# A change to a kernel

A Trainium2 kernel in Tile for eight cores. Each change is traced through the code before it is run; then its result is given, and at the end why.

## The inputs

From the reference program:

~~~python
kernel_name = 'mk_early_fusion_d1_tok_img768_r4_b1e296'
~~~

The reference program's inputs, by name, type and shape, before any split over the cores:

~~~text
x: bfloat16 [16, 64, 64, 3]
txt: bfloat16 [16, 128, 192]
L0_tok_gamma: bfloat16 [3840]
L0_tok_beta: bfloat16 [3840]
L0_tok_W: bfloat16 [3840, 192]
L0_tok_b: bfloat16 [192]
L0_attn_w_attn: bfloat16 [192, 576]
L0_attn_b_attn: bfloat16 [576]
L0_attn_w_proj: bfloat16 [192, 192]
L0_attn_b_proj: bfloat16 [192]
L0_ffn_router_w: bfloat16 [8, 192]
L0_ffn_w1: bfloat16 [8, 192, 768]
L0_ffn_w2: bfloat16 [8, 768, 192]
~~~

## The kernel

This version passes the check below. Parts that the changes do not touch are left out, as marked.

~~~python
from concourse import mybir, bass
from concourse.masks import make_identity
from concourse.replica_groups import PhysicalAddress, get_dma_mask_from_physical, logical_to_physical_core_id
BF = mybir.dt.bfloat16
F32 = mybir.dt.float32
ALU = mybir.AluOpType
ACTF = mybir.ActivationFunctionType
AX = mybir.AxisListType
SH = ("core_a", "core_b", "hbm")
def input_shard_spec():
    return {"x": (SH, None, None, None), "txt": (SH, None, None)}
def kernel(tc, ins, outs):
    nc = tc.nc
    V, A, G, PE, SP = nc.vector, nc.scalar, nc.gpsimd, nc.tensor, nc.sync
    x, txt = ins["x"], ins["txt"]
    out = outs[0]
    with (
        tc.sbuf_pool(name="const", bufs=1) as cp,
        tc.sbuf_pool(name="wt", bufs=1) as wp,
        tc.sbuf_pool(name="work", bufs=1) as sp,
        tc.sbuf_pool(name="small", bufs=4) as sm,
        tc.psum_pool(name="ps", bufs=1) as pp,
    ):
        def psum(tag, shape, bufs, dt=F32):
            return pp.tile(shape, dt, name=tag, tag=tag, bufs=bufs)
        FRONT = tc.manual_schedule(engines={mybir.EngineType.PE, mybir.EngineType.DVE, mybir.EngineType.Activation, mybir.EngineType.Pool, mybir.EngineType.SP})
        FRONT.__enter__()
        T = sp.tile([32, 18, 54], BF, name="T")
        Wt = wp.tile([128, 2, 15, 192], BF, name="Wt")
# ... lines 30 to 41 left out
        G.dma_start(out=T[4:32, 0, 3:51], in_=xr[0:7, 15].rearrange("a (j f) -> a j f", j=4))
        G.dma_start(out=T[0:28, 17, 3:51], in_=xr[1:8, 0].rearrange("a (j f) -> a j f", j=4))
        idf = cp.tile([128, 128], F32, name="idf")
        make_identity(nc, idf[:])
        gT = cp.tile([128, 2, 15], BF, name="gT")
        bT = cp.tile([128, 2, 15], BF, name="bT")
        G.dma_start(out=gT[:], in_=ins["L0_tok_gamma"].rearrange("(h p s) -> p h s", h=2, p=128))
        G.dma_start(out=bT[:], in_=ins["L0_tok_beta"].rearrange("(h p s) -> p h s", h=2, p=128))
        ht = sp.tile([128, 2, 192], BF, name="ht")
        SP.dma_start(out=ht[:].rearrange("p i d -> p (i d)"), in_=txt.rearrange("b (q i) d -> (b q) (i d)", i=2))
        SP.dma_start(out=Wt[:, 0, 8:15], in_=Wv[:, 0, 8:15])
        wz = cp.tile([128, 512], BF, name="wz")
        V.memset(wz[:], 0.0)
        pTs = [psum("S", [128, 2, 512], 2) for _ in range(2)]
        def warm(cols, pw=None):
            if pw is None:
                pw = psum("m", [128, 512], 2)
            while cols > 0:
                n = min(cols, 512)
                PE.matmul(out=pw[:, 0:n], lhsT=wz[:, 0:128], rhs=wz[:, 0:n], start=True, stop=True)
                cols -= n
        pw0 = psum("O", [128, 512], 1)
        warm(512 * 10, pw0)
        wa = wp.tile([128, 576], BF, name="wa")
        wb = wp.tile([65, 576], BF, name="wb")
        tokb = cp.tile([1, 192], BF, name="tokb")
# ... lines 68 to 73 left out
        wpj = wp.tile([128, 3, 192], BF, name="wpj")
        rw = cp.tile([8, 192], BF, name="rw")
        w1a = wp.tile([128, 8, 768], BF, name="w1a")
        w1b = wp.tile([128, 8, 384], BF, name="w1b")
        w2 = wp.tile([128, 8, 6, 192], BF, name="w2")
        V.memset(wpj[:], 0.0)
        cw = cp.tile([32, 18, 18, 3], BF, name="cw")
        V.memset(cw[:], 1.0)
        V.memset(cw[:, 1:17, 1:17, :], 4.0)
        eps = cp.tile([128, 3], F32, name="eps")
# ... lines 84 to 86 left out
        xB = sp.tile([65, 2, 160], BF, name="xB")
        V.memset(xB[64:65], 1.0)
        xiB = sp.tile([65, 4, 32], BF, name="xiB")
        V.memset(xiB[64:65], 1.0)
        ones1 = cp.tile([1, 32], BF, name="ones1")
# ... lines 92 to 94 left out
        idb = cp.tile([128, 128], BF, name="idb")
        V.tensor_copy(out=idb[:], in_=idf[:])
        seam = cp.tile([32, 2], F32, name="seam")
        for u in range(2):
            V.tensor_reduce(out=seam[:, u : u + 1], in_=idf[0:32, 0:32].rearrange("p (b i j) -> p b i j", b=2, i=4)[:, :, 1 - u : 4 - u, :], axis=AX.XYZ, op=ALU.add)
        Tn = sp.tile([32, 3, 18, 48], BF, name="Tn")
        V.tensor_copy(out=Tn[:, 1, 1:17], in_=T[:, 1:17, 3:51])
        V.tensor_copy(out=Tn[:, 0, 1:17], in_=T[:, 1:17, 0:48])
        A.copy(out=Tn[:, 2, 1:17], in_=T[:, 1:17, 6:54])
        for u in range(2):
            V.tensor_scalar(out=T[:, 17 * u], in0=T[:, 17 * u], scalar1=seam[:, u : u + 1], scalar2=None, op0=ALU.mult)
        V.tensor_copy(out=Tn[:, 1, 0:18:17], in_=T[:, 0:18:17, 3:51])
        Tw = sp.tile([32, 972], F32, name="Tw")
        Tq = sp.tile([32, 972], F32, name="Tq")
        s1 = sm.tile([32, 1], F32, name="s1")
        s2 = sm.tile([32, 1], F32, name="s2")
        Tf = T[:].rearrange("p a b -> p (a b)")
        G.tensor_tensor(out=Tw[:], in0=Tf, in1=cw[:].rearrange("p a b c -> p (a b c)"), op=ALU.mult)
        gb = cp.tile([128, 30, 2, 16], BF, name="gb")
        G.tensor_copy(out=gb[:, :, 0], in_=gT[:].rearrange("p h s -> p (h s)").unsqueeze(2).to_broadcast([128, 30, 16]))
        G.tensor_copy(out=gb[:, :, 1], in_=bT[:].rearrange("p h s -> p (h s)").unsqueeze(2).to_broadcast([128, 30, 16]))
        DYX = [(1, 1), (1, 0), (1, 2), (0, 1), (2, 1)]
        ORD = [0, 1, 2, 3, 4]
# ... lines 118 to 124 left out
        def norm_stats(h, P, mv):
            st = sm.tile([128, 6], F32, name="st")
            V.bn_stats(out=st[:P], in_=h)
            V.bn_aggr(out=mv, in_=st[:P])
        def rstd(rs, var, P, k):
            ln = sm.tile([128, 3], F32, name="ln")
            n = var.shape[1]
            A.activation(out=ln[:P, 0:n], in_=var, func=ACTF.Ln, bias=eps[:P, k : k + 1])
            A.activation(out=rs, in_=ln[:P, 0:n], func=ACTF.Exp, scale=-0.5)
        def normed(o, h, mean, rs):
            V.tensor_scalar(out=o, in0=h, scalar1=mean, scalar2=rs, op0=ALU.subtract, op1=ALU.mult)
        xA = sp.tile([128, 2, 160], BF, name="xA")
        mvt = sm.tile([128, 2, 2], F32, name="mvt")
        rst_ = sm.tile([128, 2], F32, name="rst_")
# ... lines 139 to 141 left out
        tokT = sp.tile([128, 2, 15, 32], BF, name="tokT")
        def tok_evac(h):
            V.tensor_tensor(out=tokT[:, h], in0=pTs[h][:, 0].bitcast(BF)[:, 0:480].rearrange("p (k t) -> p k t", k=15), in1=gT[:, h, :].unsqueeze(2).to_broadcast([128, 15, 32]), op=ALU.mult)
        pbt = psum("Z", [128, 512], 1)
        def tok_const(h):
            for n in range(15 * h, 15 * h + 15):
                j = n % 4
                PE.matmul(out=pbt[32 * j : 32 * j + 32, 0:192], lhsT=gb[:, n].rearrange("p a b -> p (a b)"), rhs=Wt[:, h, n % 15], start=n < 4, stop=n >= 26, tile_position=(0, 32 * j))
        def tok_mm(h):
            for n in range(15 * h, 15 * h + 15):
                j = n % 4
                PE.matmul(out=pk[32 * j : 32 * j + 32, 0:192], lhsT=tokT[:, h, n % 15], rhs=Wt[:, h, n % 15], start=n < 4, stop=n >= 26, tile_position=(0, 32 * j))
        tok_evac(0)
        xns = []
        for i in range(2):
            xn = sm.tile([128, 192], BF, name="xn")
# ... lines 158 to 160 left out
        S4 = cp.tile([128, 32], BF, name="S4")
# ... lines 162 to 166 left out
        wqa = wp.tile([128, 2, 12, 2, 16], BF, name="wqa")
        wqb = wp.tile([65, 2, 12, 2, 16], BF, name="wqb")
# ... lines 169 to 178 left out
        qT = sp.tile([128, 3, 288], BF, name="qT")
        kT = sp.tile([128, 3, 256], BF, name="kT")
        def qk(pq, t, g, rhsA, rhsB):
            PE.matmul(out=pq, lhsT=wqa[:, t, 4 * g : 4 * g + 4].rearrange("p h u d -> p (h u d)"), rhs=rhsA, start=True, stop=False)
            PE.matmul(out=pq, lhsT=wqb[:, t, 4 * g : 4 * g + 4].rearrange("p h u d -> p (h u d)"), rhs=rhsB, start=False, stop=True)
        def text_qk(g, t, e=None):
            pq = psum("m", [128, 512], 2)
            qk(pq[:, 0:256], t, g, xA[:, :, 0:128], xB[:, :, 0:128])
            dst = (qT, kT)[t][:, g, 0:256]
            A.copy(out=dst, in_=pq[:, 0:256])
        junk = sp.tile([32, 972], BF, name="junk")
        A.activation(out=junk[:], in_=Tw[:], func=ACTF.Identity, scale=-1.0 / 3840.0, accum_out=s1[:])
# ... lines 191 to 193 left out
        V.scalar_tensor_tensor(out=Tq[:], in0=Tw[:], scalar=-1.0 / 3840.0, in1=Tf, op0=ALU.mult, op1=ALU.mult, accum_out=s2[:])
        tok_const(1)
        betw = sp.tile([128, 192], BF, name="betw")
        A.copy(out=betw[:], in_=pbt[:, 0:192])
        def text_v(b):
            pv = psum("m", [128, 512], 2)
            PE.matmul(out=pv[:, 0:192], lhsT=xA[:, b, 0:128], rhs=wa[:, 384:576], start=True, stop=False)
            PE.matmul(out=pv[:, 0:192], lhsT=xB[:, b, 0:128], rhs=wb[:, 384:576], start=False, stop=True)
            return pv
        def v_evac(b, pv):
            V.tensor_copy(out=vt[:, b, :, 0:16], in_=pv[:, 0:192].rearrange("p (h d) -> p h d", h=12))
        Pt = sp.tile([128, 2, 4, 3, 128], BF, name="Pt")
# ... lines 206 to 220 left out
        var = sm.tile([32, 1], F32, name="var")
        V.scalar_tensor_tensor(out=var[:], in0=s1[:], scalar=s1[:], in1=s2[:], op0=ALU.mult, op1=ALU.add)
        V.tensor_scalar(out=var[:], in0=var[:], scalar1=-1.0, scalar2=0.0, op0=ALU.mult, op1=ALU.max)
        rsx = sm.tile([32, 1], F32, name="rsx")
        tok_mm(1)
        tokp = sp.tile([128, 192], BF, name="tokp")
        A.copy(out=tokp[:], in_=pk[:, 0:192])
        lnx = sm.tile([32, 1], F32, name="lnx")
        A.activation(out=lnx[:], in_=var[:], func=ACTF.Ln, bias=eps[:32, 1:2])
        pc = psum("Z", [128, 512], 1)
        PE.matmul(out=pc[0:32, 0:192], lhsT=S4[:, 0:1].to_broadcast([128, 32]), rhs=betw[:], start=True, stop=True)
        PE.matmul(out=pc[0:32, 192:384], lhsT=S4[:, 16:17].to_broadcast([128, 32]), rhs=betw[:], start=True, stop=False)
        PE.matmul(out=pc[0:32, 192:384], lhsT=ones1[:], rhs=tokb[:], start=False, stop=True)
        gbs = sp.tile([32, 384], F32, name="gbs")
        A.copy(out=gbs[:], in_=pc[0:32, 0:384])
        pi = psum("O", [128, 512], 1)
        PE.matmul(out=pi[0:32, 0:192], lhsT=S4[:], rhs=tokp[:], start=True, stop=True)
        A.activation(out=rsx[:], in_=lnx[:], func=ACTF.Exp, scale=-0.5)
# ... lines 239 to 242 left out
        hx = sp.tile([32, 192], F32, name="hx")
        V.scalar_tensor_tensor(out=hx[:], in0=gbs[:, 0:192], scalar=s1[:], in1=pi[0:32, 0:192], op0=ALU.mult, op1=ALU.add)
        hi = sp.tile([32, 192], F32, name="hi")
        V.scalar_tensor_tensor(out=hi[:], in0=hx[:], scalar=rsx[:], in1=gbs[:, 192:384], op0=ALU.mult, op1=ALU.add)
        text_qk(2, 0)
        text_qk(2, 1)
        mvi = sm.tile([32, 2], F32, name="mvi")
        rsi = sm.tile([32, 1], F32, name="rsi")
# ... lines 251 to 266 left out
        hi2 = sp.tile([128, 2, 192], BF, name="hi2")
        G.memset(hi2[32:64], 0.0)
        G.memset(hi2[64:128], 0.0)
        vt = sp.tile([128, 2, 12, 32], BF, name="vt")
        G.memset(vt[:, :, :, 16:32], 1.0)
        on32 = cp.tile([128, 128], BF, name="on32")
        G.memset(on32[:], 1.0)
        onbd = cp.tile([128, 4, 32], BF, name="onbd")
        vbd = sp.tile([128, 3, 4, 32], BF, name="vbd")
        kbd = sp.tile([128, 3, 4, 32], BF, name="kbd")
        qbd = sp.tile([128, 3, 4, 32], BF, name="qbd")
        imgb = cp.tile([128, 2], F32, name="imgb")
        V.tensor_reduce(out=imgb[:], in_=idf[:].rearrange("p (j b m) -> p b j m", j=4, b=2), axis=AX.XY, op=ALU.add)
        V.tensor_scalar(out=imgb[:], in0=imgb[:], scalar1=1e6, scalar2=-1000010.0, op0=ALU.mult, op1=ALU.add)
        bm = cp.tile([128, 2, 4], F32, name="bm")
        V.tensor_reduce(out=bm[:, 0], in_=idf[:].rearrange("p (j m) -> p j m", j=4), axis=AX.X, op=ALU.add)
        V.tensor_reduce(out=bm[:, 1], in_=idf[:].rearrange("p (j m) -> p j m", j=4)[:, :, 0:16], axis=AX.X, op=ALU.add)
        G.tensor_copy(out=onbd[:], in_=bm[:, 0].unsqueeze(2).to_broadcast([128, 4, 32]))
        G.tensor_copy(out=vbd[:, :, :, 16:32], in_=bm[:, 0].unsqueeze(1).unsqueeze(3).to_broadcast([128, 3, 4, 16]))
        xni = sm.tile([32, 192], BF, name="xni")
        normed(xni[:], hi[:], mvi[:, 0:1], rsi[:])
# ... lines 288 to 296 left out
        xiA = sp.tile([128, 4, 32], BF, name="xiA")
        rwA = cp.tile([128, 8], BF, name="rwA")
        rwB = cp.tile([128, 8], BF, name="rwB")
        G.memset(rwB[0:64], 0.0)
        pt = psum("Z", [128, 2, 128], 1, BF)
        PE.transpose(out=pt[:, 0, 0:32], in_=xni[:, 0:128], identity=idb[0:32, 0:32])
        PE.transpose(out=pt[0:64, 1, 0:32], in_=xni[:, 128:192], identity=idb[0:32, 0:32])
        V.tensor_copy(out=xiA[:], in_=pt[:, 0, 0:32].unsqueeze(1).to_broadcast([128, 4, 32]))
        V.tensor_copy(out=xiB[0:64], in_=pt[0:64, 1, 0:32].unsqueeze(1).to_broadcast([64, 4, 32]))
        v_evac(1, pvs[1])
        warm(256, pwO)
        text_s(1, 0)
        pqi = psum("O", [128, 512], 1)
        for t in (1, 0):
            for g in range(3):
                o = 96 * t + 32 * g
                qk(pqi[:, o : o + 32], t, g, xiA[:, 0], xiB[:, 0])
        V.tensor_tensor(out=qbd[:], in0=pqi[:, 0:96].rearrange("p (g s) -> p g s", g=3).unsqueeze(2).to_broadcast([128, 3, 4, 32]), in1=bm[:, 1].unsqueeze(1).unsqueeze(3).to_broadcast([128, 3, 4, 32]), op=ALU.mult)
        V.tensor_tensor(out=kbd[:], in0=pqi[:, 96:192].rearrange("p (g s) -> p g s", g=3).unsqueeze(2).to_broadcast([128, 3, 4, 32]), in1=bm[:, 1].unsqueeze(1).unsqueeze(3).to_broadcast([128, 3, 4, 32]), op=ALU.mult)
        V.tensor_copy(out=qT[:, :, 256:288], in_=pqi[:, 0:96].rearrange("p (g s) -> p g s", g=3))
        pvi = psum("Z", [128, 512], 1)
        PE.matmul(out=pvi[:, 0:192], lhsT=xiA[:].rearrange("p j t -> p (j t)"), rhs=wa[:, 384:576], start=True, stop=False)
        PE.matmul(out=pvi[:, 0:192], lhsT=xiB[:].rearrange("p j t -> p (j t)"), rhs=wb[:, 384:576], start=False, stop=True)
        V.tensor_tensor(out=vbd[:, :, :, 0:16], in0=pvi[:, 0:192].rearrange("p (g j d) -> p g j d", g=3, j=4), in1=bm[:, 0].unsqueeze(1).unsqueeze(3).to_broadcast([128, 3, 4, 16]), op=ALU.mult)
        text_s(1, 1)
        warm(384)
        pOs, pZs = [None] * 2, [None] * 2
        def text_pv(b):
            pOs[b] = pO = psum("S", [128, 2, 512], 2)[:, 0]
            for g in range(3):
                for j in range(4):
                    PE.matmul(out=pO[32 * j : 32 * j + 32, 128 * g : 128 * g + 128], lhsT=vt[:, b, 4 * g + j], rhs=Pt[:, b, j, g], start=g == 0, stop=False, tile_position=(0, 32 * j))
        def text_z(b):
            pZs[b] = pZ = psum("Zm"[b], [128, 512], 1 + b)
            for j in range(4):
                PE.matmul(out=pZ[32 * j : 32 * j + 32, 0:384], lhsT=on32[:, 0:32], rhs=Pt[:, b, j].rearrange("p g s -> p (g s)"), start=True, stop=False, tile_position=(0, 32 * j))
        Pq = sp.tile([128, 2, 3, 4, 16], BF, name="Pq")
        Pi = sp.tile([128, 2, 432], BF, name="Pi")
        psq = psum("m", [128, 512], 2)
        for b in range(2):
            for g in range(3):
                o = 192 * b + 64 * g
                PE.matmul(out=psq[:, o : o + 64], lhsT=kT[:, g, b * 128 : b * 128 + 128], rhs=qbd[:, g, :, 16 * b : 16 * b + 16], start=True, stop=True)
        text_pv(0)
        psis = []
        for b in range(2):
            psi = psum("mO"[b], [128, 512], 2 - b)
            psis.append(psi)
            for g in range(3):
                PE.matmul(out=psi[:, 128 * g : 128 * g + 128], lhsT=kbd[:, g].rearrange("p j s -> p (j s)"), rhs=qT[:, g, b * 128 : b * 128 + 128], start=True, stop=True)
            for g in range(3):
                PE.matmul(out=psi[:, 384 + 16 * g : 400 + 16 * g], lhsT=kbd[:, g].rearrange("p j s -> p (j s)"), rhs=qT[:, g, 256 + 16 * b : 272 + 16 * b], start=True, stop=True)
        A.activation(out=Pq[:].rearrange("p b g j t -> p (b g j t)"), in_=psq[:, 0:384], func=ACTF.Exp, scale=0.25, bias=eps[:, 2:3])
        for b in range(2):
            A.activation(out=Pi[:, b], in_=psis[b][:, 0:432], func=ACTF.Exp, scale=0.25, bias=imgb[:, b : b + 1])
        aTt = sp.tile([128, 3, 2, 2, 64], BF, name="aTt")
        aTp = sp.tile([128, 3, 128], BF, name="aTi")
        G.memset(aTp[:, :, 32:128], 0.0)
        aTi = aTp[:, :, 0:32].rearrange("p g (u b t) -> p b g t u", u=2, b=2)
        perm = cp.tile([128, 128], BF, name="perm")
        G.memset(perm[:, 32:128], 0.0)
        G.tensor_copy(out=perm[:, 0:32].rearrange("p (u m) -> p m u", u=2), in_=idb[:, 0:32].rearrange("p (m u) -> p m u", u=2))
        text_z(0)
        text_pv(1)
        text_z(1)
        for b in range(2):
            for j in range(4):
                PE.matmul(out=pZs[b][32 * j : 32 * j + 32, 384:432], lhsT=on32[:, 0:32], rhs=Pq[:, b, :, j], start=False, stop=False, tile_position=(0, 32 * j))
            PE.matmul(out=pZs[b][:, 0:432], lhsT=onbd[:].rearrange("p j s -> p (j s)"), rhs=Pi[:, b], start=False, stop=True)
        for b in range(2):
            for g in range(3):
                for j in range(4):
                    PE.matmul(out=pOs[b][32 * j : 32 * j + 32, 384 + 16 * g : 400 + 16 * g], lhsT=vt[:, b, 4 * g + j], rhs=Pq[:, b, g, j], start=False, stop=False, tile_position=(0, 32 * j))
        lzs = sp.tile([128, 2, 432], F32, name="lz")
        rzs = sp.tile([128, 2, 432], F32, name="rz")
        for b in range(2):
            A.activation(out=lzs[:, b], in_=pZs[b][:, 0:432], func=ACTF.Ln)
        ptr = psum("Z", [128, 2, 128], 1, BF)
        PE.transpose(out=ptr[:, 0, 0:8], in_=rw[:, 0:128], identity=idb[0:8, 0:8])
        PE.transpose(out=ptr[:, 1, 0:8], in_=rw[:, 64:192], identity=idb[0:8, 0:8])
        V.tensor_copy(out=rwA[:], in_=ptr[:, 0, 0:8])
        V.tensor_copy(out=rwB[64:128], in_=ptr[64:128, 1, 0:8])
        for b in range(2):
            for g in range(3):
                PE.matmul(out=pOs[b][:, 128 * g : 128 * g + 128], lhsT=vbd[:, g].rearrange("p j s -> p (j s)"), rhs=Pi[:, b, 128 * g : 128 * g + 128], start=False, stop=False)
            for g in range(3):
                PE.matmul(out=pOs[b][:, 384 + 16 * g : 400 + 16 * g], lhsT=vbd[:, g].rearrange("p j s -> p (j s)"), rhs=Pi[:, b, 384 + 16 * g : 400 + 16 * g], start=False, stop=g == 2)
        for b in range(2):
            A.activation(out=rzs[:, b], in_=lzs[:, b], func=ACTF.Exp, scale=-1.0)
        for b in range(2):
            pO, rz = pOs[b], rzs[:, b]
            V.tensor_tensor(out=aTt[:, :, :, b, :].rearrange("p g i q -> p (g i) q"), in0=pO[:, 0:384].rearrange("p (g q) -> p g q", q=64), in1=rz[:, 0:384].rearrange("p (g q) -> p g q", q=64), op=ALU.mult)
        for b in range(2):
            pO, rz = pOs[b], rzs[:, b]
            V.tensor_tensor(out=aTi[:, b], in0=pO[:, 384:432].rearrange("p (g t u) -> p g t u", g=3, u=2), in1=rz[:, 384:432].rearrange("p (g t u) -> p g t u", g=3, u=2), op=ALU.mult)
        h2t = sp.tile([128, 2, 192], F32, name="h2t")
        h2i = sp.tile([32, 192], F32, name="h2i")
        x2 = sp.tile([128, 3, 256], BF, name="x2")
        G.tensor_copy(out=hi2[0:32, 0], in_=hi[:])
        G.tensor_tensor(out=hi2[0:32, 1], in0=hi[:], in1=hi2[0:32, 0], op=ALU.subtract)
        G.memset(x2[:, 2], 0.0)
        x2A = sp.tile([128, 384], BF, name="x2A")
        x2B = sp.tile([128, 384], BF, name="x2B")
        mv2 = sm.tile([128, 3, 2], F32, name="mv2")
        G.memset(x2A[:, 288:384], 0.0)
        G.memset(x2B[:, 288:384], 0.0)
        G.memset(mv2[:], 1.0)
        ut = cp.tile([128, 128], BF, name="ut")
        G.memset(ut[:], 1.0)
        G.affine_select(out=ut[:], in_=ut[:], compare_op=ALU.is_gt, fill=0.0, base=0, pattern=[[1, 128]], channel_multiplier=-1)
        slot = cp.tile([128, 128], BF, name="slot")
        sloti = cp.tile([128, 128], mybir.dt.int32, name="sloti")
        G.iota(sloti[:], pattern=[[1, 128]], base=-256, channel_multiplier=0)
        G.tensor_copy(out=slot[:], in_=sloti[:])
        ps_ = sp.tile([128, 3, 8], F32, name="pos")
        G.memset(ps_[:, 2], 1.0)
        TOK = [(0, 128), (1, 128), (2, 32)]
        hps = [psum("m", [128, 512], 2)[:, 0:192], psum("m", [128, 512], 2)[:, 0:192], psum("O", [128, 512], 1)[:, 0:192]]
        for i in range(2):
            PE.matmul(out=hps[i], lhsT=idb[:], rhs=ht[:, i], start=True, stop=False)
            PE.matmul(out=hps[2], lhsT=perm[:], rhs=hi2[:, i], start=i == 0, stop=False)
        warm(512 * 3, psum("Z", [128, 512], 1))
        for i, P in TOK:
            for g in range(3):
                lhs = aTt[:, g, i].rearrange("p b q -> p (b q)") if i < 2 else aTp[:, g]
                PE.matmul(out=hps[i], lhsT=lhs, rhs=wpj[:, g], start=False, stop=g == 2)
        pwS = psum("S", [128, 2, 512], 2)[:, 0]
        warm(512 * 6, pwS)
        rs2 = sm.tile([128, 3], F32, name="rs2")
        sts = [sm.tile([128, 6], F32, name="st2", tag="st2") for _ in range(3)]
        hs = [h2t[:, 0], h2t[:, 1], h2i[:]]
        for part in (TOK[0:2], TOK[2:3]):
            for i, P in part:
                V.bn_stats(out=sts[i][:P], in_=hps[i][0:P])
            for i, P in part:
                V.bn_aggr(out=mv2[:P, i], in_=sts[i][:P])
            i, P = part[-1]
            rstd(rs2[0:P, part[0][0] : i + 1], mv2[0:P, part[0][0] : i + 1, 1], P, 0)
        nb2 = sm.tile([128, 1], F32, name="nb2")
        V.scalar_tensor_tensor(out=nb2[:], in0=mv2[:, 1, 0:1], scalar=-1.0, in1=rs2[:, 1:2], op0=ALU.mult, op1=ALU.mult)
        A.activation(out=x2[:, 1, 0:192], in_=hps[1], func=ACTF.Identity, scale=rs2[:, 1:2], bias=nb2[:])
        for i, P in (TOK[0], TOK[2]):
            normed(x2[0:P, i, 0:192], hps[i][0:P], mv2[0:P, i, 0:1], rs2[0:P, i : i + 1])
        for i, P in TOK:
            A.copy(out=hs[i], in_=hps[i][0:P])
        for i in range(3):
            P = TOK[i][1]
# ... lines 444 to 446 left out
        for i in range(3):
            PE.transpose(out=ptA[:, i], in_=x2[:, i, 0:128], identity=idb[:])
            PE.transpose(out=ptB[:, i], in_=x2[:, i, 64:192], identity=idb[:])
        V.tensor_copy(out=x2A[:, 0:288], in_=ptA[:].rearrange("p i t -> p (i t)")[:, 0:288])
        V.tensor_copy(out=x2B[:, 0:288], in_=ptB[:].rearrange("p i t -> p (i t)")[:, 0:288])
        warm(512, pwS)
        pl = psum("O", [128, 512], 1)
        for i in range(3):
            PE.matmul(out=pl[:, 8 * i : 8 * i + 8], lhsT=x2A[:, i * 128 : i * 128 + 128], rhs=rwA[:], start=True, stop=False)
            PE.matmul(out=pl[:, 8 * i : 8 * i + 8], lhsT=x2B[:, i * 128 : i * 128 + 128], rhs=rwB[:], start=False, stop=True)
        warm(512 * 2, pwS)
        lg = pl[:, 0:24].rearrange("p (i e) -> p i e", i=3)
        mx = sp.tile([128, 3, 8], F32, name="mx")
        for i in range(3):
            V.max(out=mx[:, i], in_=lg[:, i])
        mk = sp.tile([128, 3, 8], BF, name="mk")
        V.tensor_tensor(out=mk[:], in0=lg, in1=mx[:, :, 1:2].to_broadcast([128, 3, 8]), op=ALU.is_ge)
        ld = sp.tile([128, 3, 8], F32, name="ld")
        V.tensor_tensor(out=ld[:], in0=lg, in1=mx[:, :, 0:1].to_broadcast([128, 3, 8]), op=ALU.subtract)
        pp_ = psum("Z", [128, 512], 1)
        for i in range(3):
            for i2 in range(i):
                PE.matmul(out=pp_[:, 8 * i : 8 * i + 8], lhsT=on32[:], rhs=mk[:, i2], start=i2 == 0, stop=False)
            PE.matmul(out=pp_[:, 8 * i : 8 * i + 8], lhsT=ut[:], rhs=mk[:, i], start=i == 0, stop=True)
        warm(512, pwS)
        ex = sp.tile([128, 3, 8], F32, name="ex")
        A.activation(out=ex[:], in_=ld[:], func=ACTF.Exp)
        den = sp.tile([128, 3], F32, name="den")
        gate = sp.tile([128, 3, 8], F32, name="gate")
        gd = sp.tile([1, 1], F32, name="gd")
        A.activation(out=gd[:], in_=ex[0:1, 0, 0:1], func=ACTF.Gelu_apprx_tanh)
        V.scalar_tensor_tensor(out=ps_[:, 0:2], in0=mk[:, 0:2], scalar=-256.0, in1=pp_[:, 0:16].rearrange("p (i e) -> p i e", i=2), op0=ALU.mult, op1=ALU.add)
        V.scalar_tensor_tensor(out=ps_[0:32, 2], in0=mk[0:32, 2], scalar=-256.0, in1=pp_[0:32, 16:24], op0=ALU.mult, op1=ALU.add)
        FRONT.__exit__(None, None, None)
        oa = psum("O", [128, 512], 1)
        ob = psum("Z", [128, 512], 1)
        every = sp.tile([128, 8, 384], BF, name="every")
        everi = sp.tile([16, 8, 2, 192], BF, name="everi")
        st_ = [dict() for _ in range(8)]
        pr_ = [dict() for _ in range(4)]
        def onehot(e):
            k, u = e // 2, e % 2
            if u == 0:
                pr_[k]["Gm"] = sp.tile([128, 3, 2, 128], BF, name="Gm", tag="Gm", bufs=3)
            for i in range(3):
                V.tensor_scalar(out=pr_[k]["Gm"][:, i, u], in0=slot[:], scalar1=ps_[:, i, e : e + 1], scalar2=None, op0=ALU.is_equal)
        def gated(e, eng=V):
            st_[e]["Gg"] = Gg = sp.tile([128, 3, 128], BF, name="Gg", tag="Gg", bufs=7)
            for i in range(3):
                eng.tensor_scalar(out=Gg[:, i], in0=slot[:], scalar1=ps_[:, i, e : e + 1], scalar2=gate[:, i, e : e + 1], op0=ALU.is_equal, op1=ALU.mult)
        def scat_mat(e, ps):
            pst = ps.bitcast(BF)
            for i in range(3):
                PE.transpose(out=pst[:, 128 * i : 128 * i + 128], in_=st_[e]["Gg"][:, i], identity=idb[:])
        def scat_evac(e, ps, eng):
            st_[e]["St"] = St = sp.tile([128, 384], BF, name="St", tag="St", bufs=4)
            eng(out=St[:], in_=ps.bitcast(BF))
        def gather(k):
            Gm = pr_[k]["Gm"]
            pr_[k]["xg"] = xg = sp.tile([128, 2, 2, 128], BF, name="xg", tag="xg", bufs=2)
            for us in ((0, 1), (1, 2)) if k == 0 else ((0, 2),):
                us = slice(*us)
                px = psum("m", [128, 2, 2, 128], 2)
                for c in range(2):
                    for i in range(3):
                        PE.matmul(out=px[:, c, us], lhsT=x2[:, i, 128 * c : 128 * c + 128], rhs=Gm[:, i, us], start=i == 0, stop=i == 2)
                if k == 0:
                    A.copy(out=xg[:, :, us], in_=px[:, :, us])
                else:
                    V.tensor_copy(out=xg[:, :, us], in_=px[:, :, us])
        def up(k):
            xg = pr_[k]["xg"]
            p1s = [psum("S", [128, 2, 512], 2) for _ in range(2)]
            def wide(e2, first):
                e, p1 = 2 * k + e2, p1s[e2]
                for i in range(3):
                    for u in range(2):
                        f = 384 * u + 128 * i
                        PE.matmul(out=p1[:, u, 128 * i : 128 * i + 128], lhsT=w1a[:, e, f : f + 128], rhs=xg[:, 0, e2], start=first and i == 0, stop=not first and i == 2)
            def narrow(e2, first):
                e, p1 = 2 * k + e2, p1s[e2]
                for i in range(3):
                    for u in range(2):
                        r = slice(64 * u, 64 * u + 64)
                        PE.matmul(out=p1[:, u, 128 * i : 128 * i + 128], lhsT=w1b[r, e, 128 * i : 128 * i + 128], rhs=xg[r, 1, e2], start=first and i == 0, stop=not first and i == 2, tile_position=(64 * u, 0))
            for n, part in enumerate((wide, narrow) if k == 0 else (narrow, wide)):
                for e2 in range(2):
                    part(e2, n == 0)
                    if n == 1:
                        st_[2 * k + e2]["gl"] = gl = sp.tile([128, 2, 384], BF, name="gl", tag="gl", bufs=3)
                        A.activation(out=gl[:], in_=p1s[e2][:, :, 0:384], func=ACTF.Gelu_apprx_tanh)
        def down(e):
            gl = st_[e]["gl"]
            py = psum("m", [128, 512], 2)
            if e < 6:
                scat_mat(e, py[:, 192:384])
            if e == 6:
                count_ok(py[:, 384:385])
            for k in range(6):
                PE.matmul(out=py[:, 0:192], lhsT=gl[:, k // 3, 128 * (k % 3) : 128 * (k % 3) + 128], rhs=w2[:, e, k], start=k == 0, stop=k == 5)
            st_[e]["ys"] = ys = sp.tile([128, 192], BF, name="ys", tag="ys", bufs=4)
            V.tensor_copy(out=ys[:], in_=py[:, 0:192])
            if e == 6:
                flag_in(py[0:1, 384:385])
            if e < 6:
                scat_evac(e, py[:, 192:384], A.copy)
        def scatter(e):
            St, ys = st_[e]["St"], st_[e]["ys"]
            for i in range(2):
                PE.matmul(out=oa[:, 192 * i : 192 * i + 192], lhsT=St[:, 128 * i : 128 * i + 128], rhs=ys[:], start=e == 0 and i == 0, stop=e == 7 and i == 1)
            PE.matmul(out=ob[:, 0:192], lhsT=St[:, 256:384], rhs=ys[:], start=e == 0, stop=e == 7)
        ok1 = sm.tile([128, 1], F32, name="ok1")
        ok2 = sm.tile([128, 1], BF, name="ok2")
        ov = sp.tile([128, 24], F32, name="ov")
        ova = sm.tile([128, 1], F32, name="ova")
        lzm = sm.tile([128, 2], F32, name="lzm")
        flag = sm.tile([1, 1], mybir.dt.int32, name="flag")
        def judge(b):
            V.tensor_reduce(out=lzm[:, b : b + 1], in_=lzs[:, b], axis=AX.X, op=ALU.max, apply_absolute_value=True)
        def judge1():
            psf = ps_[:].rearrange("p i e -> p (i e)")
            V.tensor_scalar(out=ov[:], in0=psf, scalar1=-128.0, scalar2=None, op0=ALU.is_ge)
            V.scalar_tensor_tensor(out=ov[:], in0=psf, scalar=0.0, in1=ov[:], op0=ALU.is_lt, op1=ALU.mult, accum_out=ova[:])
        def judge2():
            G.tensor_scalar(out=ok1[:], in0=lzm[:, 0:1], scalar1=lzm[:, 1:2], scalar2=40.0, op0=ALU.max, op1=ALU.is_lt)
            G.tensor_scalar(out=ova[:], in0=ova[:], scalar1=0.5, scalar2=128.0, op0=ALU.is_lt, op1=ALU.add)
            G.tensor_tensor(out=ok2[:], in0=ova[:], in1=ok1[:], op=ALU.mult)
        def count_ok(pf):
            PE.matmul(out=pf, lhsT=ok2[:].to_broadcast([128, 128]), rhs=on32[:, 0:1], start=True, stop=True)
        def flag_in(pf):
            V.tensor_copy(out=flag[:], in_=pf)
        with tc.manual_schedule(engines={mybir.EngineType.PE, mybir.EngineType.DVE, mybir.EngineType.Activation, mybir.EngineType.Pool}):
            onehot(0)
            onehot(1)
            gather(0)
            V.tensor_reduce(out=den[:], in_=ex[:], axis=AX.X, op=ALU.add)
            V.reciprocal(out=den[:], in_=den[:])
            V.tensor_tensor(out=gate[:], in0=ex[:], in1=den[:].unsqueeze(2).to_broadcast([128, 3, 8]), op=ALU.mult)
            for e in range(2, 4):
                onehot(e)
            for e in (1, 6, 7):
                gated(e, G)
            G.memset(every[:], 0.0)
            G.memset(everi[:], 0.0)
            for k in range(4):
                a, b = 2 * k, 2 * k + 1
                up(k)
                if k < 3:
                    gated(a)
                if 0 < k < 3:
                    gated(b)
                if k < 3:
                    gather(k + 1)
                if k == 3:
                    psS = psum("m", [128, 512], 2)
                    scat_mat(a, psS[:, 0:192])
                    scat_mat(b, psS[:, 192:384])
                    scat_evac(a, psS[:, 0:192], V.tensor_copy)
                    scat_evac(b, psS[:, 192:384], V.tensor_copy)
                if k > 0:
                    scatter(a - 2)
                    if k < 3:
                        scatter(a - 1)
                down(a)
                if k < 2:
                    onehot(a + 4)
                if k == 2:
                    judge(0)
                    judge1()
                down(b)
                if k < 2:
                    onehot(b + 4)
                if k == 2:
                    judge(1)
                    judge2()
            for e in (5, 6, 7):
                scatter(e)
            sound = nc.values_load(flag[0:1, 0:1], engines=[mybir.EngineType.PE, mybir.EngineType.Activation, mybir.EngineType.DVE], min_val=0, max_val=128 * 129)
        mine = sp.tile([128, 384], BF, name="mine")
        minei = sp.tile([32, 192], BF, name="minei")
        V.tensor_tensor(out=mine[:], in0=oa[:, 0:384], in1=h2t[:].rearrange("p i d -> p (i d)"), op=ALU.add)
        V.tensor_tensor(out=minei[:], in0=ob[0:32, 0:192], in1=h2i[:], op=ALU.add)
        def slow_attention():
            for b in range(2):
                for g in range(3):
                    kx = sp.tile([128, 4, 128], BF, name="kx", tag="kx", bufs=1)
                    V.tensor_tensor(out=kx[:], in0=kT[:, g, 128 * b : 128 * b + 128].unsqueeze(1).to_broadcast([128, 4, 128]), in1=bm[:, 1].unsqueeze(2).to_broadcast([128, 4, 128]), op=ALU.mult)
                    own = slice(16 * b, 16 * b + 16)
                    for q0, P, dst in ((128 * b, 128, aTt[:, g, :, b, :]), (256 + 16 * b, 16, aTi[:, b, g])):
                        sc = psum("S", [128, 2, 512], 2)
                        PE.matmul(out=sc[0:P, 0], lhsT=qT[:, g, q0 : q0 + P], rhs=kx[:].rearrange("p j s -> p (j s)"), start=True, stop=True)
                        PE.matmul(out=sc[0:P, 1, 0:128], lhsT=qT[:, g, q0 : q0 + P], rhs=kbd[:, g].rearrange("p j s -> p (j s)"), start=True, stop=True)
                        st = sc[0:P, 0].rearrange("p (j s) -> p j s", j=4)
                        si = sc[0:P, 1, 0:128].rearrange("p (j s) -> p j s", j=4)[:, :, own]
                        m2 = sm.tile([128, 2, 4], F32, name="m2", tag="m2", bufs=1)
                        V.tensor_reduce(out=m2[0:P, 0], in_=st, axis=AX.X, op=ALU.max)
                        V.tensor_reduce(out=m2[0:P, 1], in_=si, axis=AX.X, op=ALU.max)
                        V.tensor_tensor(out=m2[0:P, 0], in0=m2[0:P, 0], in1=m2[0:P, 1], op=ALU.max)
                        ds = sp.tile([128, 4, 144], F32, name="ds", tag="ds", bufs=1)
                        V.tensor_tensor(out=ds[0:P, :, 0:128], in0=st, in1=m2[0:P, 0].unsqueeze(2).to_broadcast([P, 4, 128]), op=ALU.subtract)
                        V.tensor_tensor(out=ds[0:P, :, 128:144], in0=si, in1=m2[0:P, 0].unsqueeze(2).to_broadcast([P, 4, 16]), op=ALU.subtract)
                        A.activation(out=ds[0:P], in_=ds[0:P], func=ACTF.Exp, scale=0.25)
                        V.tensor_reduce(out=m2[0:P, 1], in_=ds[0:P], axis=AX.X, op=ALU.add)
                        V.reciprocal(out=m2[0:P, 1], in_=m2[0:P, 1])
                        pr = sp.tile([128, 5, 128], BF, name="pr", tag="pr", bufs=1)
                        pri = pr[0:P, 4].rearrange("p (j s) -> p j s", j=4)
                        V.memset(pr[0:P, 4], 0.0)
                        V.tensor_tensor(out=pr[0:P, 0:4], in0=ds[0:P, :, 0:128], in1=m2[0:P, 1].unsqueeze(2).to_broadcast([P, 4, 128]), op=ALU.mult)
                        V.tensor_tensor(out=pri[:, :, own], in0=ds[0:P, :, 128:144], in1=m2[0:P, 1].unsqueeze(2).to_broadcast([P, 4, 16]), op=ALU.mult)
                        pp5 = psum("m", [128, 5, 128], 2, BF)
                        for k in range(5):
                            PE.transpose(out=pp5[:, k, 0:P], in_=pr[0:P, k], identity=idb[0:P, 0:P])
                        prT = sp.tile([128, 5, 128], BF, name="prT", tag="prT", bufs=1)
                        A.copy(out=prT[:, :, 0:P], in_=pp5[:, :, 0:P])
                        po = psum("O", [128, 512], 1)
                        PE.matmul(out=po[0:P, 0:128], lhsT=prT[:, 4, 0:P], rhs=vbd[:, g].rearrange("p j s -> p (j s)"), start=True, stop=False)
                        for j in range(4):
                            PE.matmul(out=po[0:P, 32 * j : 32 * j + 32], lhsT=prT[:, j, 0:P], rhs=vt[:, b, 4 * g + j], start=False, stop=j == 3)
                        ao = sp.tile([128, 128], BF, name="ao", tag="ao", bufs=1)
                        V.tensor_copy(out=ao[0:P], in_=po[0:P, 0:128])
                        pa = psum("Z", [128, 128], 1, BF)
                        PE.transpose(out=pa[:, 0:P], in_=ao[0:P], identity=idb[0:P, 0:P])
                        V.tensor_copy(out=dst, in_=pa[:, 0:P].rearrange("p (i q) -> p i q", i=2) if P == 128 else pa[:, 0:P].rearrange("p (t u) -> p t u", u=2))
            for i, P in TOK:
                ph = psum("m", [128, 512], 2)
                for g in range(3):
                    lhs = aTt[:, g, i].rearrange("p b q -> p (b q)") if i < 2 else aTp[:, g, 0:P]
                    PE.matmul(out=ph[0:P, 0:192], lhsT=lhs, rhs=wpj[:, g], start=g == 0, stop=g == 2 and i < 2)
                if i < 2:
                    V.tensor_tensor(out=hs[i], in0=ph[0:P, 0:192], in1=ht[:, i], op=ALU.add)
                else:
                    for u in range(2):
                        PE.matmul(out=ph[0:P, 0:192], lhsT=perm[:, 0:P], rhs=hi2[:, u], start=False, stop=u == 1)
                    V.tensor_copy(out=hs[i], in_=ph[0:P, 0:192])
                norm_stats(hs[i], P, mv2[0:P, i])
# ... lines 682 to 684 left out
        def slow_experts():
            x2D = sp.tile([128, 384], BF, name="x2D")
            for c, xt in ((0, x2A), (1, x2D)):
                px = psum("m", [128, 3, 128], 2, BF)
                for i in range(3):
                    PE.transpose(out=px[:, i], in_=x2[:, i, 128 * c : 128 * c + 128], identity=idb[:])
                V.tensor_copy(out=xt[:], in_=px[:].rearrange("p i t -> p (i t)"))
            pl = psum("O", [128, 512], 1)
            for i in range(3):
                tk = slice(128 * i, 128 * i + 128)
                PE.matmul(out=pl[:, 8 * i : 8 * i + 8], lhsT=x2A[:, tk], rhs=rwA[:], start=True, stop=False)
                PE.matmul(out=pl[:, 8 * i : 8 * i + 8], lhsT=x2D[:, tk], rhs=rwB[:], start=False, stop=True)
            lg = pl[:, 0:24].rearrange("p (i e) -> p i e", i=3)
            for i in range(3):
                V.max(out=mx[:, i], in_=lg[:, i])
            V.tensor_tensor(out=mk[:], in0=lg, in1=mx[:, :, 1:2].to_broadcast([128, 3, 8]), op=ALU.is_ge)
            V.tensor_tensor(out=ld[:], in0=lg, in1=mx[:, :, 0:1].to_broadcast([128, 3, 8]), op=ALU.subtract)
            A.activation(out=ex[:], in_=ld[:], func=ACTF.Exp)
            V.tensor_reduce(out=den[:], in_=ex[:], axis=AX.X, op=ALU.add)
            V.reciprocal(out=den[:], in_=den[:])
            V.tensor_tensor(out=gate[:], in0=ex[:], in1=den[:].unsqueeze(2).to_broadcast([128, 3, 8]), op=ALU.mult)
            V.tensor_tensor(out=gate[:], in0=gate[:], in1=mk[:], op=ALU.mult)
            for e in range(8):
                gl = sp.tile([128, 6, 384], BF, name="gls", tag="gls", bufs=2)
                for k in range(6):
                    u, f = k // 3, 128 * (k % 3)
                    r = slice(64 * u, 64 * u + 64)
                    pu = psum("m", [128, 512], 2)
                    PE.matmul(out=pu[:, 0:384], lhsT=w1a[:, e, 128 * k : 128 * k + 128], rhs=x2A[:], start=True, stop=False)
                    PE.matmul(out=pu[:, 0:384], lhsT=w1b[r, e, f : f + 128], rhs=x2D[r], start=False, stop=True, tile_position=(64 * u, 0))
                    A.activation(out=gl[:, k], in_=pu[:, 0:384], func=ACTF.Gelu_apprx_tanh)
                for i, P in TOK:
                    py = psum("S", [128, 2, 512], 2)[:, 0]
                    for k in range(6):
                        PE.matmul(out=py[0:P, 0:192], lhsT=gl[:, k, 128 * i : 128 * i + P], rhs=w2[:, e, k], start=k == 0, stop=k == 5)
                    V.scalar_tensor_tensor(out=hs[i], in0=py[0:P, 0:192], scalar=gate[0:P, i, e : e + 1], in1=hs[i], op0=ALU.mult, op1=ALU.add)
            A.copy(out=mine[:], in_=h2t[:].rearrange("p i d -> p (i d)"))
            A.copy(out=minei[:], in_=h2i[:])
        with tc.If(sound < 128 * 129, preferred_fallthrough_block=False):
            with tc.If(sound < 128 * 128):
                slow_attention()
# ... lines 726 to 728 left out
        A.dma_start(out=out.rearrange("(r b) t d -> r b t d", b=2)[0, :, 16:144].rearrange("b (q i) d -> b q (i d)", i=2), in_=mine[:])
        with tc.collective(replica_groups=[list(range(8))], shared_outs=[every[:], everi[:]], sems=5) as cc:
            halves = [slice(0, 64), slice(64, 128)]
            for arm in tc.SwitchCoreId([mybir.EngineType.Pool]):
                rank = arm.logical % 8
                phys = [logical_to_physical_core_id(arm.logical - rank + r, arm.node_id_4) for r in range(8)]
                to = PhysicalAddress.from_phys(phys[0], node_id=arm.node_id_4)
                masks = [get_dma_mask_from_physical(p, phys[0]) for p in phys]
                parts = [(every[h], mine[h], cc.sems[2 * (rank > 3) + u]) for u, h in enumerate(halves)] + [(everi[:, :, u], minei[16 * u : 16 * u + 16], cc.sems[4]) for u in range(2)]
                for dst, src, sem in parts if rank else parts[2:]:
                    cc.remote_dma(dst[:, rank], src, remote_sem=sem, pid=to.pnc, routing_id=to.rid, dma_engine_mask=masks[rank])
                if rank == 0:
# ... lines 741 to 744 left out
                    cc.wait_inc(cc.sems[4], 2 * sum(n), acquire=[everi[:]])
        for eng, b, r in ((SP, 0, slice(1, 4)), (SP, 1, slice(1, 4)), (G, 0, slice(4, 8)), (SP, 1, slice(4, 8))):
            eng.dma_start(out=ot[b, :, r], in_=every[64 * b : 64 * b + 64, r])
        for b in range(2):
            (A if b else SP).dma_start(out=oi[b], in_=everi[8 * b : 8 * b + 8].rearrange("p r u d -> p r (u d)"))
~~~

## The check

Each version is built for the chip and then run in the instruction-level simulator with its race detector on. The run must end, and the outputs must be finite and agree with the reference within bounds. A version can fail by a data race, a semaphore race, a deadlock, NaN or inf, wrong values, a read of memory that it has not written, or a refusal by the build. The simulator fills memory that was never written with NaN and refuses most reads of bytes that still belong to an earlier tile. Tile gives a tile its slot at its first write; tiles of one tag take their slots in the order in which the code first writes them, while other ready work may be reordered; a deadlock over slots is found when the kernel is built. The race detector takes semaphore waits and drains, with what follows from them, as order. Queue order serves between TensorE's matmuls and transposes, except in the row-tile case below; on another engine it does not order a compute instruction's write after an earlier compute instruction's read, whatever the distance. It also counts as data races, when nothing orders them, two engines on one PSUM bank and 32-partition quadrant, reads included; two matmuls from different row tiles of one tiling mode into one bank and quadrant; and two Pool instructions in which different Q7 cores both read or both write the same 16 partitions, the cores being counted from each operand's start partition. A wait on an engine's compute instruction covers its earlier compute instructions. Most reads of SBUF or PSUM bytes last written under another tensor's name are refused, padding included.

## Change 1, to the kernel above

~~~diff
--- before.py
+++ after.py
@@ -410,6 +410,17 @@
         G.tensor_copy(out=slot[:], in_=sloti[:])
         ps_ = sp.tile([128, 3, 8], F32, name="pos")
         G.memset(ps_[:, 2], 1.0)
+        sel = cp.tile([128, 8, 128], BF, name="sel")
+        selc = cp.tile([128, 8], F32, name="selc")
+        G.tensor_tensor(out=selc[:], in0=idf[:, 0:8], in1=idf[:, 8:16], op=ALU.add)
+        G.tensor_copy(out=sel[:], in_=selc[:].unsqueeze(2).to_broadcast([128, 8, 128]))
+        slbi = cp.tile([128, 1], mybir.dt.int32, name="slbi")
+        G.iota(slbi[:], pattern=[[0, 1]], base=256, channel_multiplier=-1)
+        slb = cp.tile([128, 1], F32, name="slb")
+        G.tensor_copy(out=slb[:], in_=slbi[:])
+        pg = sp.tile([128, 3, 128], BF, name="pg")
+        G.memset(pg[:], 0.0)
+        pgT = sp.tile([128, 384], BF, name="pgT")
         TOK = [(0, 128), (1, 128), (2, 32)]
         hps = [psum("m", [128, 512], 2)[:, 0:192], psum("m", [128, 512], 2)[:, 0:192], psum("O", [128, 512], 1)[:, 0:192]]
         for i in range(2):
@@ -490,17 +501,29 @@
                 pr_[k]["Gm"] = sp.tile([128, 3, 2, 128], BF, name="Gm", tag="Gm", bufs=3)
             for i in range(3):
                 V.tensor_scalar(out=pr_[k]["Gm"][:, i, u], in0=slot[:], scalar1=ps_[:, i, e : e + 1], scalar2=None, op0=ALU.is_equal)
-        def gated(e, eng=V):
-            st_[e]["Gg"] = Gg = sp.tile([128, 3, 128], BF, name="Gg", tag="Gg", bufs=7)
+        def gates():
+            V.tensor_scalar(out=pg[:, :, 8:16], in0=gate[:], scalar1=0.5, scalar2=None, op0=ALU.mult)
+            V.tensor_copy(out=pg[:, :, 0:8], in_=ps_[:])
+        def gates_T():
+            pt = psum("m", [128, 3, 128], 2, BF)
             for i in range(3):
-                eng.tensor_scalar(out=Gg[:, i], in0=slot[:], scalar1=ps_[:, i, e : e + 1], scalar2=gate[:, i, e : e + 1], op0=ALU.is_equal, op1=ALU.mult)
+                PE.transpose(out=pt[:, i], in_=pg[:, i], identity=idb[:])
+            V.tensor_copy(out=pgT[:], in_=pt[:].rearrange("p i t -> p (i t)"))
         def scat_mat(e, ps):
-            pst = ps.bitcast(BF)
-            for i in range(3):
-                PE.transpose(out=pst[:, 128 * i : 128 * i + 128], in_=st_[e]["Gg"][:, i], identity=idb[:])
-        def scat_evac(e, ps, eng):
+            PE.matmul(out=ps, lhsT=sel[:, e], rhs=pgT[:, 0:288], start=True, stop=True)
+        def scat_evac(e, ps, on_act):
+            wd = sp.tile([128, 288], BF, name="wd", tag="wd", bufs=3)
+            if on_act:
+                A.activation(out=wd[:], in_=ps, func=ACTF.Relu, bias=slb[:])
+            else:
+                V.tensor_scalar(out=wd[:], in0=ps, scalar1=slb[:], scalar2=0.0, op0=ALU.add, op1=ALU.max)
+            st_[e]["wd"] = wd
+        def scat_finish(e):
             st_[e]["St"] = St = sp.tile([128, 384], BF, name="St", tag="St", bufs=4)
-            eng(out=St[:], in_=ps.bitcast(BF))
+            if e < 4:
+                V.memset(St[:, 288:384], 0.0)
+            wd = st_[e]["wd"]
+            V.scalar_tensor_tensor(out=St[:, 0:288], in0=wd[:], scalar=0.75, in1=wd[:], op0=ALU.is_lt, op1=ALU.mult)
         def gather(k):
             Gm = pr_[k]["Gm"]
             pr_[k]["xg"] = xg = sp.tile([128, 2, 2, 128], BF, name="xg", tag="xg", bufs=2)
@@ -539,17 +562,17 @@
             gl = st_[e]["gl"]
             py = psum("m", [128, 512], 2)
             if e < 6:
-                scat_mat(e, py[:, 192:384])
+                scat_mat(e, py[:, 192:480])
             if e == 6:
                 count_ok(py[:, 384:385])
             for k in range(6):
                 PE.matmul(out=py[:, 0:192], lhsT=gl[:, k // 3, 128 * (k % 3) : 128 * (k % 3) + 128], rhs=w2[:, e, k], start=k == 0, stop=k == 5)
             st_[e]["ys"] = ys = sp.tile([128, 192], BF, name="ys", tag="ys", bufs=4)
-            V.tensor_copy(out=ys[:], in_=py[:, 0:192])
+            V.tensor_scalar(out=ys[:], in0=py[:, 0:192], scalar1=2.0, scalar2=None, op0=ALU.mult)
             if e == 6:
                 flag_in(py[0:1, 384:385])
             if e < 6:
-                scat_evac(e, py[:, 192:384], A.copy)
+                scat_evac(e, py[:, 192:480], True)
         def scatter(e):
             St, ys = st_[e]["St"], st_[e]["ys"]
             for i in range(2):
@@ -584,25 +607,23 @@
             V.tensor_tensor(out=gate[:], in0=ex[:], in1=den[:].unsqueeze(2).to_broadcast([128, 3, 8]), op=ALU.mult)
             for e in range(2, 4):
                 onehot(e)
-            for e in (1, 6, 7):
-                gated(e, G)
+            gates()
             G.memset(every[:], 0.0)
             G.memset(everi[:], 0.0)
             for k in range(4):
                 a, b = 2 * k, 2 * k + 1
                 up(k)
-                if k < 3:
-                    gated(a)
-                if 0 < k < 3:
-                    gated(b)
+                if k == 0:
+                    gates_T()
                 if k < 3:
                     gather(k + 1)
                 if k == 3:
-                    psS = psum("m", [128, 512], 2)
-                    scat_mat(a, psS[:, 0:192])
-                    scat_mat(b, psS[:, 192:384])
-                    scat_evac(a, psS[:, 0:192], V.tensor_copy)
-                    scat_evac(b, psS[:, 192:384], V.tensor_copy)
+                    for e in (a, b):
+                        ps = psum("m", [128, 512], 2)[:, 0:288]
+                        scat_mat(e, ps)
+                        scat_evac(e, ps, False)
+                    for e in (a, b):
+                        scat_finish(e)
                 if k > 0:
                     scatter(a - 2)
                     if k < 3:
@@ -616,6 +637,9 @@
                 down(b)
                 if k < 2:
                     onehot(b + 4)
+                if k < 3:
+                    scat_finish(a)
+                    scat_finish(b)
                 if k == 2:
                     judge(1)
                     judge2()
~~~

### Trace

1. The diff, hunk by hunk.
 - Hunk 1, in FRONT on Pool: new `sel` [128,8,128] BF, `selc` [128,8] F32, `slbi` int32, `slb` F32, `pg` [128,3,128] BF zeroed, and `pgT` [128,384] BF, which is not yet written.
 - Hunk 2: `gated` (tag "Gg", 7 buffers) goes. `gates` and `gates_T` appear, the latter with a tile of PSUM tag "m". `scat_mat` becomes one matmul, `scat_evac` writes `wd` (tag "wd", 3 buffers), and `scat_finish` writes `St` (tag "St", 4 buffers).
 - Hunk 3: in `down`, the slice grows to `py[:, 192:480]`, `ys` is doubled, and the evacuation, on ACT as before, becomes a Relu activation.
 - Hunk 4: `gates()` replaces the Pool `gated` calls, `gates_T` is called at k = 0, and k = 3 takes two "m" tiles instead of one.
 - Hunk 5: `scat_finish(a)` and `scat_finish(b)` follow `down(b)` for k < 3.

2. Hunk 1, are the operands legal and written? `idf` is filled by `make_identity` in full before the first read. `selc[p,e]` is 1 where p = e or p = e + 8. `sel` copies it along 128 columns. `iota` with base 256 and multiplier -1 gives 256 - p, converted to F32 in `slb`. All are SBUF operands, so Pool may use them. Each partition is read by the core that wrote it, and Tile adds the waits. `G.memset(pg[:], 0.0)` covers the whole tile, so the transposes later read only written columns.

3. Does the arithmetic still give the scatter matrix? `pg` holds `ps_` in columns 0..7 and half the gate in columns 8..15. A chosen token has `ps_` = -256 + n, with n in 0..127 when nothing overflows; these integers are exact in bf16. The matmul gives row s the value -256 + n + g/2. Adding `slb` = 256 - s gives n - s + g/2, with g at most 1.
 - n = s: g/2, from 0 to 0.5, below 0.75, so kept.
 - n = s + 1: at least 1, so dropped.
 - n = s - 1: at most -0.5, which Relu makes 0.
 - Unchosen token: at least 0 + 256 - 127 = 129, so dropped.
 `ys` times 2 restores the factor. The padded rows of the third token block have `ps_` = 1.0, but columns from 288 are not fed to the matmul. Values are sound for columns 0..287.

4. `gates_T`: is `pgT` complete before `scat_mat(0)`? The three transposes fill `pt` [128,3,128] BF, 768 bytes in one bank, and `V.tensor_copy(out=pgT[:], ...)` writes all 384 columns. The call stands after `up(0)` and before `down(0)`. `gates()` comes after `gate` is formed, and `ps_` was finished in FRONT. This closes.

5. PSUM in `down`. `py[:, 192:480]` ends at byte 1920 of a 2048-byte bank. For e = 6 `count_ok` uses column 384, but no `scat_mat` runs there. The scatter matmul is a complete group with `start=True, stop=True`; the next `start` at k = 0 clears bits in the bank, not data, as the Trainium skill's PSUM page says. Nothing later accumulates in 192:480. ACT reads 192:480 and VectorE reads 0:192 of one bank; Tile's bank tracking orders any same-bank pair of two engines within a tile.

6. Slots of "m" at k = 3. The code takes a tile for e = 6, evacuates it on VectorE, takes another for e = 7, evacuates it, and only then does `down(6)` take a third. Each evacuation is emitted before the tile that must reuse its slot. At k = 0 `pt` sits between `gather(0)` and `gather(1)`, and its only reader is emitted at once. No cycle is visible.

7. The new ACT and VectorE instructions. `Relu` takes `slb` as a [128,1] bias and the skill's ScalarE page puts relu in every set. `scalar_tensor_tensor` takes `wd` twice, both starting in partition 0, so no quadrants differ. "wd" has 3 buffers and each pair is consumed by `scat_finish` in the same trip, so the third trip's tiles find free slots.

8. Space: out go 7 × 768 = 5376 bytes. In come 2048 + 768 + 768 + 3 × 576 = 5312, plus `selc`, `slbi` and `slb` at small padded sizes. Growth is tens of bytes, and the total cannot be formed from the printed lines.

9. `St`, traced by tile. Is every column that `scatter` reads written in that same tile? `scatter` reads `lhsT=St[:, 256:384]` for `ob`. `scat_finish` writes `St[:, 0:288]` always, and 288:384 only under `if e < 4: V.memset(St[:, 288:384], 0.0)`.
 - e = 0 and 1, at k = 0: slots 0 and 1, memset and product, all 384 columns.
 - e = 2 and 3, at k = 1: slots 2 and 3, likewise complete.
 - e = 4, at k = 2: `sp.tile([128, 384], BF, name="St", tag="St", bufs=4)` makes a new tile. It takes the slot of e = 0, freed after `scatter(0)` at k = 1. Only 0:288 is written.
 The code relies on the zeros that the e = 0 tile left in 288:384 of the slot. Those bytes would indeed be zero on a chip, but they belong to the earlier tile.

10. Does anything write 288:384 of the e = 4 tile before its read? `scatter(a - 2)` at k = 3 is `scatter(4)`. Between `scat_finish(4)` and it there are `scat_finish(5)`, `up(3)` and the `scat_finish` of 6 and 7, each on its own tile. The removed `eng(out=St[:], in_=ps.bitcast(BF))` used to write the full 384 columns every time. Now the third matmul of `scatter(4)` reads columns 256..383, of which 96 were last written under the e = 0 tile. The check refuses such a read, padding included. That rows 32..127 of `ob` are never used does not help, because the refused read is that of the operand. The same occurs for e = 5, 6 and 7.

11. Could slot order rescue this? With four slots and eight tiles, at least four tiles must reuse a slot, and no tile from e = 4 on gets a memset. No schedule gives them written columns.

12. Weighing. Arithmetic, PSUM use, slot order and operands close. The one fault is certain on every schedule: `scatter(4)` reads `St[:, 288:384]`, bytes still belonging to the first `St` tile. Nothing before it is seen to fail, apart from a small unformed risk of space. The forecast is a refused read of another tile's data.

Verdict before the run: it reads memory that it has not written, or goes out of bounds (chance of passing: 5 in 100).

### Result

The version read memory that it had not written, or went out of bounds.

~~~text
concourse.bass_interp.WorkerFailure: Worker process crashed during simulation: 1 (exit code 1), 2 (exit code 1), 3 (exit code 1), 4 (exit code 1), 5 (exit code 1), 6 (exit code 1), 7 (exit code 1), 8 (exit code 1)
Worker 1 raised RuntimeError: Attempt to read data for sbuf tensor St_1065 (id: 150) accessed memory that's potentially conflicting with
- St_905 (line 522, id: 131)
(The other workers' errors are in this exception's `raised`, and on stderr.)
~~~

## Trying a fix

Steps 9 and 10 found this fault: the tile read, `St_1065`, has no write to columns 288:384, so `St_905`, named with line 522, still owns those bytes. A repair can write them for every `e`; dropping the guard `if e < 4` does so.

~~~diff
--- before.py
+++ after.py
@@ -521,6 +521,5 @@
         def scat_finish(e):
             st_[e]["St"] = St = sp.tile([128, 384], BF, name="St", tag="St", bufs=4)
-            if e < 4:
-                V.memset(St[:, 288:384], 0.0)
+            V.memset(St[:, 288:384], 0.0)
             wd = st_[e]["wd"]
             V.scalar_tensor_tensor(out=St[:, 0:288], in0=wd[:], scalar=0.75, in1=wd[:], op0=ALU.is_lt, op1=ALU.mult)
~~~

Each `St` tile now gets its product in 0:288 and zeros in 288:384 before `scatter` reads 384 columns. The four new memsets need the slots of e = 0 to 3, whose `scatter` calls all stand before them, so no slot cycle arises, and no space is added. The remaining risk is a fault behind the crash, in the values of the later experts or the soundness flag, since the run ended before its outputs were compared. Chance of passing: 90 in 100.

The patched version passed the check.

The run confirms that an unconditional memset ends the refusal and that no other fault shows in the check; it was not run on a chip. The patch cures the fault and keeps the whole change except the saving of four memsets, for e = 4 to 7. Another place to mend is the third matmul of `scatter`: by the printed lines it could read `St[:, 256:288]` and write `ob[0:32, 0:192]`. No run tested that.

## Why change 1 failed

The deciding rule is the check's own: most reads of bytes last written under another tensor's name are refused, padding included. Before the change, `eng(out=St[:], in_=ps.bitcast(BF))` wrote all 384 columns of each tile.

On a chip the stale bytes would be the earlier tile's zeros if the slots rotate as assumed; even otherwise they reach only rows 32 to 127 of `ob`, while the result uses `ob[0:32, 0:192]`. By the code only the checker objects, so on a chip the added memsets would change no value that the result uses.

The trace in hindsight. The forecast was right, by the right cause. Steps 9 and 10 decided it and hold: the conditional memset, then the search for any later write before `scatter(4)`. The slot assignment in step 9, e = 4 over e = 0, is an assumption; the message fits it but names no expert.

The first run stopped at this read, so it did not settle the values and PSUM use of steps 3 to 5 and 7; that the version was built and reached simulation settled the slot order of steps 6 and 7 and the space of step 8. The patched version keeps the gate arithmetic, the "m" tiles and every tile size, and it passed, which clears the remaining doubts for the simulator and the inputs of the check.

To carry over. When an edit replaces a whole-tile write by a partial one plus padding set only on the first trips, check each later tile of that tag: most reads are refused unless every column they take is written under that tile's own name, even where the slot already holds the right bytes.
